# A change to a kernel

A Trainium2 kernel in raw Bass. Each change is traced through the code before it is run; then its result is given, and at the end why.

## The inputs

The reference program's inputs, by name, type and shape:

~~~text
L0_attn_x: float32 [4, 1024, 256]
L0_attn_in_proj_w: float32 [2176, 256]
L0_attn_conv_w: float32 [1024, 1, 4]
L0_attn_conv_b: float32 [1024]
L0_attn_A_param: float32 [16, 64, 64]
L0_attn_ln_w: float32 [1024]
L0_attn_ln_b: float32 [1024]
L0_attn_out_proj_w: float32 [256, 1024]
L0_ffn_router_weight: float32 [16, 256]
L0_ffn_e_bias: float32 [16]
L0_ffn_gate_w: float32 [16, 128, 256]
L0_ffn_up_w: float32 [16, 128, 256]
L0_ffn_down_w: float32 [16, 256, 128]
L0_ffn_sh_gate_w: float32 [256, 256]
L0_ffn_sh_up_w: float32 [256, 256]
L0_ffn_sh_down_w: float32 [256, 256]
~~~

## The kernel

This version passes the check below. Parts that the changes do not touch are left out, as marked.

~~~python
from contextlib import ExitStack
from dataclasses import dataclass, field
import math
import concourse.bass as bass
from concourse import mybir
P = 128
D = 256
KT = D // P
TOK = 4096
TILE = 512
SUB = TILE // P
NT = TOK // TILE
E = 16
SH = 2
NU = SH + E
GROUPS = 4
EPG = E // GROUPS
NB = TOK // P
GT = (3, 3, 2)
NG = len(GT)
TILE0 = [sum(GT[0:g]) for g in range(NG)]
GB = [SUB * n for n in GT]
GMAX = max(GB)
NP = NB // 2
PAIR0 = [2 * t for t in TILE0]
PAD = E * (P - 1)
BLOCKS = [sum(GB[0:g + 1]) for g in range(NG)]
TILES = -(-((4 * TOK + PAD + (E - 4) * (P - 1)) // P) // 4) * 4
READY = [(4 * P * n - PAD) // P // 4 * 4 for n in BLOCKS[0:-1]] + [TILES]
USED = [-(-((4 * P * n + PAD) // P) // 4) * 4 for n in BLOCKS[0:-1]] + [TILES]
TILE_AT = [0] + READY[0:-1]
RP = [(b - a) // 2 for a, b in zip(TILE_AT, READY)]
XQ = 4
YO = 4
GBUF = 4
REST_SCATTER = (2, 1, 1)
REST_GATHER = (0, 0, 0)
PIECES_W = [(0, SH), (SH, SH + 6), (SH + 6, SH + 11), (SH + 11, NU)]
FIRST_NORMALIZE = {("route", 5): 3, ("both", 6): 4, ("both", 8): 5, ("shared", 2): 6, ("shared", 3): 7}
SECOND_NORMALIZE = {("route", 1): 2, ("shared", 2): 3, ("both", 6): 4, ("both", 8): 5, ("route", 10): 6, ("shared", 4): 7}
HEAD = 7
START = HEAD - 1
AHEAD = 2
# ... lines 44 to 49 stand in the diff
LOGITS = ((0, 0), (1, 0), (0, 2 * P))
ROUND = 12582912.0
SENTINEL = -3.0e38
TAKEN = -2.0e38
LN_EPS = 1e-5
DI = 1024
CT = DI // P
NST = 64
HALF = P // 2
TAPS = 4
BATCH = 4
PAIRS = DI // 2
COL_Z, COL_BC, COL_CB = DI, 2 * DI, 2 * DI + P
NCOL = 2 * DI + 2 * P
MAX_RATE = 1.25
F32 = mybir.dt.float32
F32R = mybir.dt.float32r
U32 = mybir.dt.uint32
I32 = mybir.dt.int32
ALU = mybir.AluOpType
ACT = mybir.ActivationFunctionType
AX = mybir.AxisListType
def pairs_of_tiles(eng, body):
    for par in range(2):
        body(par, par)
    with eng.Fori(1, NT // 2 - 1) as i:
        for par in range(2):
            body(i * 2 + par, par)
    for par in range(2):
# ... lines 79 to 86 stand in the diff
    for r in range(0, 2 if fresh else 4):
        yield "shared", r
    for r in range(6, 10):
        yield "both", r
    for r in range(10, 12):
        yield "route", r
    if fresh:
        for r in range(2, 4):
            yield "shared", r
    else:
        yield "shared", 4
    for r in range(12, 16):
        yield "route", r
    if fresh:
        yield "shared", 4
    yield "shared", 5
    if fresh:
        for r in (10, 11):
            yield "shared", r
    for g in range(NG):
        for i in range(RP[g]):
            yield "routed", (g, i)
        if g == 0 and not fresh:
            for r in (10, 11):
                yield "shared", r
    for r in (12, 13, 14, 15):
        yield "shared", r
UNITS_OF = {"route": 0, "both": SH, "shared": SH, "routed": 1}
@dataclass
class Slot:
    event: int
    first: bool
    last: bool
    unit: int | None = None
    turns: list = field(default_factory=list)
    turn_h: int | None = None
    down: int | None = None
class Slots:
    def __init__(self, events):
        self.events = events
        self.slots, self.first, self.of_unit, self.units, self.of_output = [], {}, [], [], []
        outputs = [(kind, n) for kind, n in events if kind != "route"]
        for k in range(START, len(events)):
            kind, n = events[k]
            self.first[k] = len(self.slots)
            for u in range(max(1, UNITS_OF[kind])):
                slot = Slot(k, u == 0, u + 1 >= UNITS_OF[kind])
                if UNITS_OF[kind]:
                    slot.unit = len(self.units)
                    self.units.append((kind, n, u))
                    self.of_unit.append(len(self.slots))
                self.slots.append(slot)
        self.count = len(self.slots)
        for k in range(START + 1, len(events)):
            self.slots[self.turned_in(k)].turns.append(k)
        done = [s for s in self.slots if s.unit is not None and s.last]
        for yy, slot in enumerate(done):
            routed = self.units[slot.unit][0] == "routed"
            if routed:
                self.slots[self.of_unit[slot.unit] + TURN_H].turn_h = slot.unit
            at = self.of_unit[slot.unit] + (DOWN_ROUTED if routed else DOWN_SHARED)
            if at >= self.count:
                at = len(self.slots)
                self.slots.append(Slot(len(events), False, False))
            self.slots[at].down = yy
            self.of_output.append(slot.unit)
    def turned_in(self, k):
# ... lines 154 to 159 stand in the diff
    def put(self, name, shape, dt=F32, at=None):
        start = self.end if at is None else at
        size = (math.prod(shape[1:]) * 4 + 31) // 32 * 32
        if at is None:
            self.end += size
        self.of[name] = start
        return self.nc.alloc_sbuf_tensor_at(f"{self.label}_{name}", shape, dt, offset=start)
def ffn_stage(nc, whole, consts, label, base, banks, src, dst, scratch, w, shared_sems, nth, spots=None):
    ident, upper, ones_m = consts["ident"], consts["upper"], consts["ones"]
    places = Places(nc, label, base)
    def sb(name, shape, dt=F32):
        return places.put(name, shape, dt, spots and spots[name])
    def sem(name):
        if name not in shared_sems:
            shared_sems[name] = whole.enter_context(nc.semaphore(f"ffn_{name}"))
        return shared_sems[name]
    def sems(name, n):
        return [sem(f"{name}{i}") for i in range(n)]
    xT_ps, gu_ps, hT_ps, y_ps = banks
    fresh = nth == 0
    xT_bank = [xT_ps[:, 0], xT_ps[:, 1]] if fresh else [hT_ps[:, 0], xT_ps[:, 1]]
    hT_bank = [hT_ps[:, 0], hT_ps[:, 1]] if fresh else [hT_ps[:, 1], xT_ps[:, 0]]
    LAST = tuple(("shared", r) for r in (12, 13, 14, 15))
    EVENTS = list(ffn_events(fresh))
    OUTPUTS = [(kind, n) for kind, n in EVENTS if kind != "route"]
    def turned(k):
        return xT_bank[k % 2 if fresh or k >= HEAD else 0]
    wgu = sb("wgu", [P, E, KT, 2 * P])
    wd = sb("wd", [P, E, D])
    xq = sb("xq", [P, XQ, SUB, D])
    yo = sb("yo", [P, YO, TILE])
    xn = sb("xn", [P, NB, D])
    xin = sb("xin", [P, NT, SUB, D])
    gbuf = sb("gbuf", [P, GBUF, 4, D])
    xT = sb("xT", [P, 2, TILE])
    sg = sb("sg", [P, 2, 2 * P])
    h = sb("h", [P, 2, 2 * P])
    hT = sb("hT", [P, 4, 2 * P])
    wgu_sh = sb("wgu_sh", [P, SH, KT, 2 * P])
    wd_sh = sb("wd_sh", [P, SH, D])
    blank = gbuf[:, 0]
    score_of = [sb("score0", [P, GMAX * E]), sb("score1", [P, GMAX * E])]
    sc_of = sb("sc", [P, GMAX * E])
    pmax_of = sb("pmax", [P, GMAX * GROUPS * 2])
    pmin_of = sb("pmin", [P, GMAX * GROUPS * 2])
    top1_of = sb("top1", [P, GMAX * GROUPS])
    mid1_of = sb("mid1", [P, GMAX * GROUPS])
    mid2_of = sb("mid2", [P, GMAX * GROUPS])
    gsum_of = sb("gsum", [P, GMAX * GROUPS])
    grank_of = sb("grank", [P, GMAX * GROUPS])
    beats_of = sb("beats", [P, GMAX * GROUPS])
    gmask_of = sb("gmask", [P, GMAX * GROUPS], U32)
    seek_of = sb("seek", [P, GMAX * (E + 4)])
    found_of = sb("found", [P, GMAX * (E + 4)])
    top8_of = sb("top8", [P, GMAX * 8])
    mask_of = sb("mask", [P, GMAX * E])
    wt_of = sb("wt", [P, GMAX * E])
    tsum_of = sb("tsum", [P, GMAX])
# ... lines 218 to 225 left out
    half_neg = sb("half_neg", [P, SUB])
    idle = sb("idle", [P, 2 * NB])
    bn = sb("bn", [P, SUB, 6])
    mv = sb("mv", [P, NT, SUB, 2])
    var = sb("var", [P, NT, SUB])
    rstd = sb("rstd", [P, NT, SUB])
    nbias = sb("nbias", [P, NT, SUB])
    bounds = sb("bounds", [P, NG * 2 * E])
    sign = sb("sign", [P, NG * 2 * E])
    sizes = sb("sizes", [P, 2 * E])
    starts = sb("starts", [P, 2 * E])
    open_at, open_end, space, rest_of, limit, jump, leap = (sb(n, [P, E]) for n in
                                                            "open_at open_end space rest_of limit jump leap".split())
    seg_long, seg_short = sb("seg_long", [P, E, GB[0]]), sb("seg_short", [P, E, GB[2]])
    seg = [seg_long, seg_long, seg_short]
    rows = [sb(f"rows{g}", [P, GB[g], 4], U32) for g in range(NG)]
    w4 = [sb(f"w4_{g}", [P, GB[g], 4]) for g in range(NG)]
    e_of = sb("e_of", [P, 1])
    words = [sb(f"words{g}", [1, WORDS[g]], I32) for g in range(NG)]
    small_in = sem("small_in")
    w_in = sems("w_in", len(PIECES_W))
    init_done = sem("init_done")
    filled = sems("filled", NG)
    x_in = sems("x_in", NT)
    q_in = sems("q_in", XQ)
    var_ready = sem("var_ready")
    rstd_ready = sem("rstd_ready")
    nbias_ready = sem("nbias_ready")
    xn_ready = sem("xn_ready")
    xT_in_psum = sem("xT_in_psum")
    xT_ready = sem("xT_ready")
    logits_in_psum = sem("logits_in_psum")
    score_ready = sem("score_ready")
    mask_ready = sem("mask_ready")
    counts_in_psum = sem("counts_in_psum")
    counts_copied = sem("counts_copied")
    rows_ready = sem("rows_ready")
    weights_ready = sem("weights_ready")
    e_ready = sem("e_ready")
    words_in_psum = sem("words_in_psum")
    words_ready = sem("words_ready")
    scattered = sems("scattered", NG)
    slot_done = sem("slot_done")
    silu_done = sem("silu_done")
    gated = sem("gated")
    hT_copied = sem("hT_copied")
    part_out = sem("part_out")
    y_out = sem("y_out")
    yo_stored = sems("yo_stored", YO)
    gathered = sems("gathered", GBUF)
    combined = sem("combined")
    stored = sems("stored", NT)
    chain = sem("chain")
    xg, yg = scratch["xg"], scratch["yg"]
    src_v = src.rearrange("(t p s) d -> t p s d", p=P, s=SUB)
    dst_v = dst.rearrange("(t p s) d -> t p s d", p=P, s=SUB)
    xg_v, yg_v = (a.rearrange("(q p s) d -> q p s d", p=P, s=SUB) for a in (xg, yg))
    at_event = {e: k for k, e in enumerate(EVENTS)}
    FILL = [0] + [n // 4 for n in USED]
# ... lines 285 to 291 stand in the diff
    def routed_before(g):
        return sum(RP[0:g])
    def routed_pair(n):
        g = max(g for g in range(NG) if routed_before(g) <= n)
        return g, n - routed_before(g)
    def outputs_before(kinds, yy):
        return sum(kind in kinds for kind, _ in OUTPUTS[0:yy])
    SLOTS = Slots(EVENTS)
    UNITS = SLOTS.units
    def after_event(k):
        return START if k < START else k + 1
    def sync(sp, other):
        def load_weights(piece):
            a, b = PIECES_W[piece]
            to_gu, to_d = (wgu_sh, wd_sh) if piece == 0 else (wgu[:, a - SH:b - SH], wd[:, a - SH:b - SH])
            sp.dma_start(to_gu.rearrange("p n k c -> p n (k c)"), w["gate_up"][:, a:b, :]).then_inc(w_in[piece], 16)
            sp.dma_start(to_d[:], w["down"][:, a:b, :]).then_inc(w_in[piece], 16)
        def fill(g):
            for q in range(FILL[g], FILL[g + 1]):
                sp.dma_start(xg_v[q], blank).then_inc(filled[g], 16)
        def load_quad(load):
            for g in range(NG):
                if 2 * load == routed_before(g):
                    sp.wait_ge(scattered[g], 16 * 4 * GB[g] * (nth + 1))
            if load >= XQ:
                sp.wait_ge(slot_done, SLOTS.turned_in(at_event["routed", routed_pair(2 * (load - XQ) + 1)]) + 1)
            sp.dma_start(xq[:, load % XQ], xg_v[load]).then_inc(q_in[load % XQ], 16)
        def store_y(n):
            sp.wait_ge(y_out, n + 1)
            sp.dma_start(yg_v[n // 2][:, 2 * (n % 2):2 * (n % 2) + 2, :],
                         yo[:, n % YO, :].rearrange("p (s d) -> p s d", s=2)).then_inc(yo_stored[n % YO], 16)
        def store_tile(t):
            sp.wait_ge(combined, SUB * (t + 1))
            sp.dma_start(dst_v[t], xin[:, t]).then_inc(stored[t], 16)
        sp.dma_start(wr[:], w["router"]).then_inc(small_in, 16)
        sp.dma_start(bias[:], w["e_bias"].partition_broadcast(P)).then_inc(small_in, 16)
        def load_tiles(ts):
            for t in ts:
                sp.dma_start(xin[:, t], src_v[t]).then_inc(x_in[t], 16)
        if fresh:
            load_tiles(range(NT))
            load_weights(0)
        else:
            load_tiles(range(4))
            load_weights(0)
            yield
            load_tiles(range(4, NT - 1))
            yield
            load_tiles((NT - 1,))
        next(other, None)
        if fresh:
            sp.wait_ge(init_done, 5)
            fill(0)
        for piece in range(1, len(PIECES_W)):
            load_weights(piece)
# ... lines 347 to 361 stand in the diff
            if n == pairs - 16:
                next(other, None)
        next(other, None)
        for t in range(NT):
            if t >= TILE0[NG - 1] or ahead[t] == pairs:
                store_tile(t)
        for t in range(NT):
            sp.wait_ge(stored[t], 16)
    def gpsimd(pool, other):
        G = nc.gpsimd
        pool.wait_ge(consts["ready"], consts["count"])
        G.memset(half_neg[:], -0.5).then_inc(init_done, 1)
        G.memset(seg_long[:], 1.0).then_inc(init_done, 1)
        G.memset(seg_short[:], 1.0).then_inc(init_done, 1)
        G.memset(sign[:], 1.0).then_inc(init_done, 1)
        pool.wait_ge(init_done, 4)
        if fresh:
            G.memset(blank, 0.0).then_inc(init_done, 1)
        G.memset(seg_long[:, :, 0:1], 0.0).then_inc(init_done, 1)
        G.memset(seg_short[:, :, 0:1], 0.0).then_inc(init_done, 1)
        G.memset(sign[:, E - 1::E], 1.0 - E).then_inc(init_done, 1)
        pool.wait_ge(init_done, 7 + fresh)
        yield
        def rstd_of(t):
            pool.wait_ge(var_ready, t + 1)
            G.tensor_tensor(rstd[:, t], var[:, t], half_neg[:], ALU.pow).then_inc(rstd_ready, 1)
        rests = [0]
        def rest():
            G.tensor_tensor(idle[:, rests[0]:rests[0] + 1], ones_m[:, 0:1], half_neg[:, 0:1], ALU.pow)
            rests[0] += 1
        def scatter(g, b):
            if REST_SCATTER[g] and b and b % REST_SCATTER[g] == 0:
                rest()
            for k in range(4):
                G.indirect_dma_start(xg[0:USED[g] * P, :], bass.IndirectOffsetOnAxis(ap=rows[g][:, b, k:k + 1], axis=0),
                                     xn[:, SUB * TILE0[g] + b, :], None, bounds_check=USED[g] * P - 1,
                                     oob_is_err=False).then_inc(scattered[g], 16)
        def scatter_group(g):
            pool.wait_ge(rows_ready, g + 1)
            if fresh:
                pool.wait_ge(filled[g], 16 * (FILL[g + 1] - FILL[g]))
            for b in range(GB[g]):
                scatter(g, b)
                if fresh and g == 0 and b < 4:
                    rstd_of(4 + b)
                if not fresh and g == 0 and b in (1, 2, 4, 6):
                    rstd_of({1: 4, 2: 5, 4: 6, 6: 7}[b])
        def gather_group(g):
            upto = USED[g] // 2
            for s in range(YO):
                pool.wait_ge(yo_stored[s], 16 * len(range(s, upto, YO)))
            for b in range(GB[g]):
                n = SUB * TILE0[g] + b
                if n >= GBUF:
                    pool.wait_ge(combined, n - GBUF + 1)
                if REST_GATHER[g] and b and b % REST_GATHER[g] == 0:
                    rest()
                for k in range(4):
                    G.indirect_dma_start(gbuf[:, n % GBUF, k, :], None, yg[0:USED[g] * P, :],
                                         bass.IndirectOffsetOnAxis(ap=rows[g][:, b, k:k + 1], axis=0),
                                         bounds_check=USED[g] * P - 1,
                                         oob_is_err=False).then_inc(gathered[n % GBUF], 16)
                if g == NG - 1 and b in (2, 3, 4):
                    next(other, None)
        if fresh:
# ... lines 427 to 442 left out
    def scalar(act, other):
# ... lines 444 to 450 left out
        def take_xT(k):
            if k <= START:
                act.wait_ge(xT_in_psum, k + 1)
            A.copy(xT[:, k % 2], turned(k)).then_inc(xT_ready, 1)
        def squash(g):
# ... lines 456 to 460 left out
            A.activation(score_of[g % 2][:, 0:GB[g] * E], hT_bank[bank][:, col:col + GB[g] * E],
                         ACT.Sigmoid).then_inc(score_ready, 1)
        def silu(j):
            if UNITS[j][0] == "routed":
# ... lines 465 to 468 left out
        def take_y(yy):
            n = SLOTS.routed_before(SLOTS.of_output[yy])
# ... lines 471 to 473 left out
        if fresh:
# ... lines 475 to 482 left out
        if fresh:
            yield
        for k, (kind, n) in enumerate(EVENTS[0:START]):
            if fresh and n == 5:
                squash(0)
            take_xT(k + 1)
            if not fresh:
                yield
            if not fresh and n == 5:
                squash(0)
                yield
            if fresh and (kind, n) in FIRST_NORMALIZE:
                normalize(FIRST_NORMALIZE[kind, n])
            if n < 2 and not fresh:
                normalize(n + 1)
                yield
            if not fresh and (kind, n) in SECOND_NORMALIZE and n != 1:
                normalize(SECOND_NORMALIZE[kind, n])
        for s, slot in enumerate(SLOTS.slots):
            event = EVENTS[slot.event] if slot.event < len(EVENTS) else None
            if slot.first:
                if event in (("shared", 4), ("routed", (0, 0))):
                    next(other, None)
                if fresh and event in FIRST_NORMALIZE:
                    normalize(FIRST_NORMALIZE[event])
            act.wait_ge(slot_done, s + 1)
            if slot.unit is not None:
                silu(slot.unit)
            for k in slot.turns:
                take_xT(k)
            if slot.down is not None and OUTPUTS[slot.down][0] == "routed":
                take_y(slot.down)
            if slot.last:
# ... lines 516 to 519 left out
                if not fresh and event in SECOND_NORMALIZE:
# ... lines 521 to 523 left out
    def vector(dve, other):
# ... lines 525 to 550 left out
        def by_block(tile, g, c):
            return tile[:, 0:GB[g] * c].rearrange("p (s c) -> p s c", c=c)
        def by_group(tile, g):
            return tile[:, 0:GB[g] * E].rearrange("p (s g c) -> p s g c", g=GROUPS, c=EPG)
        def pair_of(tile, g):
            return tile[:, 0:GB[g] * GROUPS * 2].rearrange("p (s g c) -> p s g c", g=GROUPS, c=2)
        def route_group_sums(g):
# ... lines 558 to 561 left out
            link(V.tensor_tensor(by_block(sc_of, g, E), by_block(score_of[g % 2], g, E),
                                 bias[:].unsqueeze(1).broadcast_to([P, GB[g], E]), ALU.add))
# ... lines 564 to 570 left out
        def route_group_ranks(g):
# ... lines 572 to 574 left out
            link(V.tensor_copy(grank, later[:].unsqueeze(1).broadcast_to([P, GB[g], GROUPS])))
# ... lines 576 to 582 left out
            link(V.copy_predicated(seek[:, :, 0:E].rearrange("p s (g c) -> p s g c", c=EPG),
                                   gmask.unsqueeze(3).broadcast_to([P, GB[g], GROUPS, EPG]), by_group(sc_of, g)))
        def route_top_experts(g):
            new_chain()
            seek, found, top8 = by_block(seek_of, g, E + 4), by_block(found_of, g, E + 4), by_block(top8_of, g, 8)
            for s in range(GB[g]):
# ... lines 589 to 591 left out
            for s in range(GB[g]):
# ... lines 593 to 596 left out
        def copy_counts(g, k):
            dve.wait_ge(counts_in_psum, g + 1)
            V.tensor_copy(counts_of[:, 0:2 * GB[g] * E], turned(k)[:, 0:2 * GB[g] * E]).then_inc(counts_copied, 1)
            dve.wait_ge(counts_copied, g + 1)
        def place_bases(g):
            new_chain()
            tot = tot_of[:, 0:E * GB[g]].rearrange("p (e s) -> p e s", e=E)
            run = run_of[:, 0:E * GB[g]].rearrange("p (e s) -> p e s", e=E)
            total = counts_of[:, GB[g] * E:2 * GB[g] * E].rearrange("p (s e) -> p e s", e=E)
# ... lines 606 to 608 left out
            n = run[:, :, GB[g] - 1]
# ... lines 610 to 633 left out
            link(V.tensor_tensor(run, run, open_at[:].unsqueeze(2).broadcast_to([P, E, GB[g]]), ALU.add))
        def place_rows(g):
            new_chain()
            run = run_of[:, 0:E * GB[g]].rearrange("p (e s) -> p s e", e=E)
            slot, s8, n = by_block(sc_of, g, E), by_block(s8_of, g, 8), 4 * GB[g]
            past, over = by_block(tot_of, g, E), by_block(found_of, g, E)
            s0, s1, s2 = (si_of[:, i * n:(i + 1) * n] for i in range(3))
            def each(of):
                return of[:].unsqueeze(1).broadcast_to([P, GB[g], E])
# ... lines 643 to 653 left out
            for s in range(GB[g]):
# ... lines 655 to 670 left out
        def name_tiles(g):
# ... lines 672 to 679 left out
            if g < NG - 1:
# ... lines 681 to 684 left out
        def route_weights(g):
            new_chain()
            wt, tsum = by_block(wt_of, g, E), tsum_of[:, 0:GB[g]]
# ... lines 688 to 692 left out
            V.tensor_tensor(wt, wt, tsum.unsqueeze(2).broadcast_to([P, GB[g], E]), ALU.mult).then_inc(weights_ready, 1)
            dve.wait_ge(weights_ready, g + 1)
        def order_weights(g, ks):
            new_chain()
            same, slot, s8 = by_block(tot_of, g, E), by_block(sc_of, g, E), by_block(s8_of, g, 8)
            for k in ks:
                link(V.tensor_tensor(same, slot, s8[:, :, k:k + 1].broadcast_to([P, GB[g], E]), ALU.is_equal))
                link(V.tensor_tensor(same, same, by_block(wt_of, g, E), ALU.mult))
                link(V.tensor_reduce(w4[g][:, :, k], same, AX.X, ALU.add))
        def gate(j):
            dve.wait_ge(silu_done, j + 1)
            if UNITS[j][0] == "routed":
# ... lines 705 to 709 left out
        def take_hT(s, j):
            dve.wait_ge(slot_done, s + 1)
            V.tensor_copy(hT[:, j % 4], hT_bank[SLOTS.routed_before(j) % 2][:, 0:2 * P]).then_inc(hT_copied, 1)
# ... lines 713 to 718 left out
        def combine(g, b):
            n = SUB * TILE0[g] + b
            r = n // 2
            new_chain()
            dve.wait_ge(part_out, outputs_before(("both", "shared"), [m for _, m in OUTPUTS].index(r)) + 1)
            dve.wait_ge(gathered[n % GBUF], 64 * (nth * NB // GBUF + n // GBUF + 1))
            for k in range(4):
                ins = V.scalar_tensor_tensor(out=xin[:, n // SUB, n % SUB, :], in0=gbuf[:, n % GBUF, k, :],
                                             scalar=w4[g][:, b, k:k + 1], in1=xin[:, n // SUB, n % SUB, :],
                                             op0=ALU.mult, op1=ALU.add)
                if k < 3:
                    link(ins)
            ins.then_inc(combined, 1)
# ... lines 732 to 752 left out
        dve.wait_ge(init_done, 7 + fresh)
        dve.wait_ge(small_in, 32)
        def first_duties(kind, n):
            if (kind, n) == ("shared", 0):
# ... lines 757 to 759 left out
            if (kind, n) == ("shared", 1):
# ... lines 761 to 763 left out
            if (kind, n) == ("both", 6):
                statistics(6)
            if (kind, n) == ("both", 7):
                shift_of(5)
                statistics(7)
            if (kind, n) == ("both", 8):
                route_piece(0, 8)
            if (kind, n) == ("both", 9):
# ... lines 772 to 776 left out
            if (kind, n) == ("shared", 2):
                route_piece(1, 1)
            if (kind, n) == ("shared", 3):
# ... lines 780 to 783 left out
            if (kind, n) == ("shared", 4):
                route_piece(1, 7)
            if (kind, n) == ("shared", 5):
                route_piece(1, 8)
            if (kind, n) == ("shared", 10):
                route_piece(1, 9)
        def second_duties(kind, n):
# ... lines 791 to 793 left out
            if (kind, n) == ("shared", 0):
                route_piece(0, 7)
            if (kind, n) == ("shared", 1):
                statistics(4)
            if (kind, n) == ("shared", 2):
                statistics(5)
            if (kind, n) == ("shared", 3):
                shift_of(4)
                route_piece(0, 8)
            if (kind, n) == ("both", 6):
                route_piece(0, 9)
                statistics(6)
            if (kind, n) == ("both", 7):
                shift_of(5)
                statistics(7)
            if (kind, n) == ("both", 9):
                shift_of(6)
            if (kind, n) == ("route", 11):
                shift_of(7)
                route_piece(1, 0)
                route_piece(1, 1)
            if (kind, n) == ("shared", 4):
                route_piece(1, 2)
            if (kind, n) == ("route", 15):
                route_piece(1, 5)
                route_piece(1, 6)
            if (kind, n) == ("shared", 5):
                route_piece(1, 7)
            if (kind, n) == ("routed", (0, 0)):
                route_piece(1, 8)
                route_piece(1, 9)
        statistics(0)
        if fresh:
            statistics(1)
            normalize(0)
            statistics(2)
            normalize(1)
            normalize(2)
            statistics(3)
            shift_of(3)
        else:
            yield
            shift_of(0)
            yield
            statistics(1)
            yield
            shift_of(1)
            statistics(2)
            yield
            shift_of(2)
            yield
            statistics(3)
            yield
            shift_of(3)
            route_piece(0, 0)
            yield
            route_piece(0, 1)
            yield
            route_piece(0, 2)
            yield
        def after(k):
            kind, n = EVENTS[k]
            for g in range(NG):
                if (kind, n) == COUNT_AT[g]:
                    copy_counts(g, after_event(k))
                if (kind, n) == PACK_AT[g]:
                    copy_words(g, after_event(k))
            if fresh:
                first_duties(kind, n)
            else:
# ... lines 864 to 874 stand in the diff
                next(other, None)
        for k in range(START):
            if fresh and EVENTS[k] == ("route", 5):
                for i in range(3):
                    route_piece(0, i)
            after(k)
        for s, slot in enumerate(SLOTS.slots):
            if slot.first and EVENTS[slot.event] == ("routed", (0, 0)):
                next(other, None)
            if slot.unit is not None:
                gate(slot.unit)
            if slot.turn_h is not None:
# ... lines 887 to 892 stand in the diff
            combine(2, b)
            next(other, None)
    def tensor(pe, other):
        T = nc.tensor
        def turn_x(k):
            kind, n = EVENTS[k]
            if kind == "routed":
                load = (routed_before(n[0]) + n[1]) // 2
                pe.wait_ge(q_in[load % XQ], 16 * (load // XQ + 1))
                of = [xq[:, load % XQ, 2 * (n[1] % 2) + s, :] for s in range(2)]
            else:
                pe.wait_ge(xn_ready, SUB * (n // 2 + 1))
                of = [xn[:, 2 * n + s, :] for s in range(2)]
            for g in range(NG):
                if k - 2 == count_event[g]:
                    pe.wait_ge(counts_copied, g + 1)
                if k - 2 == pack_event[g]:
                    pe.wait_ge(words_ready, g + 1)
            for s in range(2):
                for d in range(KT):
                    c = (2 * d + s) * P
                    last = T.transpose(turned(k)[:, c:c + P], of[s][:, d * P:(d + 1) * P], ident[:])
            return last
        def x_of(k, s, d):
            c = (2 * d + s) * P
            return xT[:, k % 2, c:c + P]
        def router(k, r):
            pe.wait_ge(xT_ready, k + 1)
            g = group_of_pair(r)
            if r == PAIR0[2]:
                pe.wait_ge(score_ready, 1)
            bank, col = LOGITS[g]
            col += 2 * (r - PAIR0[g]) * E
            for s in range(2):
                for d in range(KT):
                    last = T.matmul(hT_bank[bank][:, col + s * E:col + (s + 1) * E], x_of(k, s, d), wr[:, d, :],
                                    start=(d == 0), stop=(d == KT - 1))
            return last
        def weight(of, e):
            if isinstance(e, int):
                return of[:, e, :]
            return of[:, bass.ds(e, 1), :].rearrange("p o c -> p (o c)")
        def gate_up(j, k, experts):
            pe.wait_ge(xT_ready, k + 1)
            if j >= 2:
                pe.wait_ge(gated, j - 1)
            if UNITS[j][0] == "routed":
                for s in range(2):
                    for d in range(KT):
                        last = T.matmul(gu_ps[:, j % 2, s * 2 * P:(s + 1) * 2 * P], x_of(k, s, d),
                                        weight(wgu[:, :, d, :], experts[s]), start=(d == 0), stop=(d == KT - 1))
            else:
                for half in range(2):
                    for d in range(KT):
                        last = T.matmul(gu_ps[:, j % 2, half * 2 * P:(half + 1) * 2 * P],
                                        wgu_sh[:, experts[0], d, half * P:(half + 1) * P],
                                        xT[:, k % 2, 2 * d * P:2 * (d + 1) * P], start=(d == 0), stop=(d == KT - 1))
            return last
        def turn_h(j):
            n = SLOTS.routed_before(j)
            pe.wait_ge(gated, j + 1)
            if n >= 2:
                pe.wait_ge(hT_copied, n - 1)
            for s in range(2):
                last = T.transpose(hT_bank[n % 2][:, s * P:(s + 1) * P], h[:, j % 2, s * P:(s + 1) * P], ident[:])
            return last
        def down(yy, experts):
            j = SLOTS.of_output[yy]
            if UNITS[j][0] == "routed":
                pe.wait_ge(hT_copied, SLOTS.routed_before(j) + 1)
            else:
                pe.wait_ge(gated, j + 1)
            if yy >= 2:
                if OUTPUTS[yy - 2][0] == "routed":
                    pe.wait_ge(y_out, outputs_before(("routed",), yy - 1))
                else:
                    pe.wait_ge(part_out, outputs_before(("both", "shared"), yy - 1))
            kind = UNITS[j][0]
            units = [j] if kind == "routed" else [j - 1, j]
            for s in range(2):
                for i in units:
                    last = T.matmul(y_ps[:, yy % 2, s * D:(s + 1) * D], hT[:, i % 4, s * P:(s + 1) * P],
                                    weight(wd if kind == "routed" else wd_sh, experts[i][s]), start=(i == units[0]), stop=(i == units[-1]))
            return last
        def count(g, k):
            pe.wait_ge(mask_ready, g + 1)
            m, n = mask_of[:, 0:GB[g] * E], GB[g] * E
            T.matmul(turned(k)[:, 0:n], upper[:], m, start=True, stop=True)
            T.matmul(turned(k)[:, n:2 * n], ones_m[:], m, start=True, stop=True).then_inc(counts_in_psum, 1)
        def pack(g, k):
            pe.wait_ge(e_ready, g + 1)
            T.matmul(turned(k)[0:1, 0:WORDS[g]], e_of[:], consts["nibble"][:, 0:WORDS[g]],
                     start=True, stop=True).then_inc(words_in_psum, 1)
        def load_word(g, q):
            return pe.value_load(words[g][0:1, q:q + 1], min_val=0, max_val=(1 << 4 * PER) - 1)
        count_event, pack_event = ([after_event(at_event[e]) for e in at] for at in (COUNT_AT, PACK_AT))
        pe.wait_ge(consts["ready"], consts["count"])
        pe.wait_ge(small_in, 32)
        turn_x(0).then_inc(xT_in_psum, 1)
        if not fresh:
            yield
        for k, (kind, n) in enumerate(EVENTS[0:START]):
            early = n == 5 or not fresh
            if early:
                router(k, n).then_inc(logits_in_psum, 1)
            turn_x(k + 1).then_inc(xT_in_psum, 1)
            if not fresh:
                yield
            if not early:
                router(k, n).then_inc(logits_in_psum, 1)
        experts, word = {}, {}
        for s, slot in enumerate(SLOTS.slots):
            k = slot.event
            kind, n = EVENTS[k] if k < len(EVENTS) else (None, None)
            j = slot.unit
            if slot.first:
                for g in range(NG):
                    if k == count_event[g]:
                        pe.wait_ge(xT_ready, k + 1)
                        count(g, k)
                    if k == pack_event[g]:
                        pe.wait_ge(xT_ready, k + 1)
                        pack(g, k)
            if kind == "routed" and n == (0, 0):
                pe.wait_ge(score_ready, NG)
# ... lines 1018 to 1025 stand in the diff
                if j == 0:
                    pe.wait_ge(w_in[0], 32)
                if kind == "routed":
                    g, i = n
                    if i == 0:
                        pe.wait_ge(words_ready, g + 1)
                        word[g, 0] = load_word(g, 0)
                    ex = [(word[g, (2 * i + s) // PER] >> (4 * ((2 * i + s) % PER))) & 15 for s in range(2)]
                else:
                    ex = [UNITS[j][2]] * 2
                last = gate_up(j, k, ex)
# ... lines 1037 to 1046 stand in the diff
    return dict(sync=sync, gpsimd=gpsimd, scalar=scalar, vector=vector, tensor=tensor, places=places,
                stored=stored, yo_stored=yo_stored, part_out=part_out)
def attn_stage(nc, whole, consts, label, first, banks, src, dst, scratch, w, used):
    ident = consts["ident"]
    places = Places(nc, label, first["places"].end)
    old = first["places"].of
    def sb(name, shape, dt=F32, over=None, skip=0):
        return places.put(name, shape, dt, None if over is None else old[over] + skip)
    def sem(name):
        return whole.enter_context(nc.semaphore(f"{label}_{name}"))
    xu_ps, zy_ps, mm_ps, y_ps = banks
    K = 1024
    win_hi = sb("win_hi", [P, KT, NCOL], F32R, "wgu")
    xs = sb("xs", [P, 2, CT, TILE], F32, "wgu", 18 * K)
    win_lo = sb("win_lo", [P, KT, NCOL], F32R, "wgu", 50 * K)
    wout = sb("wout", [P, CT, 2, D], F32R, "wgu", 68 * K)
    x_ln = sb("x_ln", [P, SUB, D], F32, "wgu", 84 * K)
    xn = sb("xn", [P, SUB, D], F32, "wgu", 88 * K)
    bo_hi = sb("bo_hi", [P, 2, SUB, P], F32R, "xn", 20 * K)
    bo_lo = sb("bo_lo", [P, 2, SUB, P], F32R, "xn", 24 * K)
    X_hi = sb("X_hi", [P, DI], F32R, "xn", 28 * K)
    xT_lo = sb("xT_lo", [P, 2, KT, TILE], F32R, "xin")
    g = sb("g", [P, 4, TILE], F32, "xin", 8 * K)
    bc = sb("bc", [P, 2, TILE], F32, "xin", 16 * K)
    S = sb("S", [P, DI], F32, "xin", 20 * K)
    S_split = sb("S_split", [P, DI], F32R, "xin", 24 * K)
    sz = sb("sz", [P, DI], F32, "xin", 28 * K)
    ynT_hi = sb("ynT_hi", [P, CT, P], F32R, "gbuf")
    ynT_lo = sb("ynT_lo", [P, CT, P], F32R, "gbuf", 4 * K)
    x_res = sb("x_res", [P, SUB, D], F32, "gbuf", 8 * K)
    m_hi = sb("m_hi", [P, 2, SUB, P], F32R, "xT")
    m_lo = sb("m_lo", [P, 2, SUB, P], F32R, "xT", 4 * K)
    yn = sb("yn", [P, DI], F32, "xT", 8 * K)
    X_lo = sb("X_lo", [P, DI], F32R, "xT", 12 * K)
    c_twice = sb("c_twice", [P, 2, TILE], F32R, "score0")
    c_rest = sb("c_rest", [P, 2, TILE], F32R, "score0", 4 * K)
    tap0 = sb("tap0", [P, TILE], F32, "score0", 8 * K)
    m_full = sb("m_full", [P, SUB, P], F32, "score0", 10 * K)
    rows_a = sb("rows_a", [P, CT * NST + 2 * NST], F32, "gbuf", 4 * K)
    xT_hi = sb("xT_hi", [P, 2, KT, TILE], F32R)
    raw = sb("raw", [P, 2, TAPS - 1 + TILE])
    taps = sb("taps", [P, CT, TAPS])
    vecs = sb("vecs", [P, 3, CT])
    bias_out = sb("bias_out", [P, D])
    rate = sb("rate", [P, 1])
    tab = sb("tab", [P, 4, P])
    chunk_decay = sb("chunk_decay", [P, 1])
    causal = sb("causal", [P, P], I32)
    flag_f = sb("flag_f", [P, 2])
    flag = sb("flag", [P, 1], I32)
    half_neg = sb("half_neg", [P, SUB])
    bn = sb("bn", [P, SUB, 6])
    mv = sb("mv", [P, SUB, 2])
    var = sb("var", [P, SUB])
    rstd = sb("rstd", [P, SUB])
    zeros = sb("zeros", [P, TAPS - 1])
    expo = raw[:].rearrange("p a t -> p (a t)")[:, 0:4 * P].rearrange("p (i t) -> p i t", i=4)
    ones = raw[:].rearrange("p a t -> p (a t)")[:, 4 * P:5 * P]
    carry = sb("carry", [P, CT, TAPS - 1])
# ... lines 1106 to 1144 left out
    def sync(sp, after_it):
# ... lines 1146 to 1157 left out
        for i, name in enumerate(("conv_b", "ln_w", "ln_b")):
# ... lines 1159 to 1378 left out
    def scalar(act, after_it):
# ... lines 1380 to 1454 left out
        for n in range(YO):
            act.wait_ge(first["yo_stored"][n], 16 * len(range(n, sum(RP), YO)))
# ... lines 1457 to 1486 left out
        def tile(t, par):
            nx = 1 - par
            for q in range(SUB):
                c = SUB * t + q
                late = q == 0 and more(t, 1)
                if not (isinstance(c, int) and c == 0) and not late:
# ... lines 1493 to 1504 left out
                if late and not (isinstance(c, int) and c == 0):
# ... lines 1506 to 1554 left out
    def vector(dve, after_it):
# ... lines 1556 to 1644 left out
        for n in range(YO):
            dve.wait_ge(first["yo_stored"][n], 16 * len(range(n, sum(RP), YO)))
# ... lines 1647 to 1689 left out
        def tile(t, par):
            nx = 1 - par
            for q in range(SUB):
# ... lines 1693 to 1695 left out
                late = q == 0 and more(t, 1)
                if not start and not late:
# ... lines 1698 to 1739 left out
                if not start and late:
# ... lines 1741 to 1781 left out
    def tensor(pe, after_it):
# ... lines 1783 to 1798 left out
        def project_bc(t, par):
            for i, col in enumerate((COL_BC, COL_CB)):
# ... lines 1801 to 1895 left out
        def tile(t, par):
            nx = 1 - par
            for q in range(SUB):
# ... lines 1899 to 1901 left out
                late = q == 0 and more(t, 1)
                if not start and not late:
# ... lines 1904 to 1942 left out
                if not start and late:
# ... lines 1944 to 1993 left out
    spots.update(xin=attn["xs"], xn=attn["g"], xT=attn["x_ln"], wgu=attn["win_lo"], wd=attn["win_hi"], xq=attn["m_hi"],
                 yo=attn["c_twice"], gbuf=attn["bo_hi"], sg=attn["xT_lo"] + 4 * K, h=attn["xT_lo"] + 6 * K,
                 hT=attn["xT_hi"] + 4 * K, wgu_sh=attn["tap0"], wd_sh=first["wd_sh"])
# ... lines 1997 to 2011 left out
def program(nc, x, in_proj, out_proj, conv_w, conv_b, ln_w, ln_b, A, A_pairs, gate_up, down, router, e_bias, out):
    def scratch(name, shape):
        return nc.dram_tensor(name, shape, F32, kind="Internal").ap()
    x1, x2 = scratch("x1", [TOK, D]), scratch("x2", [TOK, D])
    ffn_w = dict(gate_up=gate_up, down=down, router=router, e_bias=e_bias)
    attn_w = dict(in_proj=in_proj, out_proj=out_proj, conv_w=conv_w, conv_b=conv_b, ln_w=ln_w, ln_b=ln_b, A=A,
                  A_pairs=A_pairs)
    with ExitStack() as whole:
# ... lines 2020 to 2022 left out
        row_no, nibble = const("row_no", [P, NG]), const("nibble", [P, max(WORDS)])
# ... lines 2024 to 2035 left out
        for g in range(NG):
# ... lines 2037 to 2054 left out
        def all_stages(eng, name):
            last = f2[name](eng, iter(()))
            middle = at[name](eng, last)
            for _ in f1[name](eng, middle):
                pass
            for _ in middle:
                pass
            for _ in last:
                pass
        with nc.Block() as block:
            @block.sync
            def _(sp):
                all_stages(sp, "sync")
            @block.gpsimd
            def _(pool):
                all_stages(pool, "gpsimd")
            @block.scalar
            def _(act):
                all_stages(act, "scalar")
            @block.vector
            def _(dve):
                all_stages(dve, "vector")
            @block.tensor
            def _(pe):
                all_stages(pe, "tensor")
def kernel(**inputs):
# ... lines 2081 to 2094 left out
    down = np.concatenate([i[ffn + "sh_down_w"].reshape(D, SH, P).transpose(1, 0, 2), i[ffn + "down_w"]])
    arrays = dict(
# ... lines 2097 to 2106 left out
        down=down.transpose(2, 0, 1),
# ... lines 2108 to 2119 left out
~~~

## The check

Each version is built for the chip and then run in the instruction-level simulator with its race detector on. The run must end, and the outputs must be finite and agree with the reference within bounds. A version can fail by a data race, a semaphore race, a deadlock, NaN or inf, wrong values, a read of memory that it has not written, or a refusal by the build. The simulator fills memory that was never written with NaN and refuses most reads of bytes that still belong to an earlier tile.

## Change 1, to the kernel above

~~~diff
--- before.py
+++ after.py
@@ -44,6 +44,7 @@
 TURN_H = 2
 DOWN_ROUTED = 4
 DOWN_SHARED = 3
+COMBINE = 4
 DIRECT = 3
 PER = 6
 WORDS = [(2 * n + PER - 1) // PER for n in RP]
@@ -79,8 +80,6 @@
         body(NT - 2 + par, par)
 def more(t, ahead):
     return not isinstance(t, int) or t + ahead < NT
-def combine_at(g, b):
-    return USED[g] // 2 + 4 + 8 * b // 5
 def ffn_events(fresh):
     for r in range(0, 6):
         yield "route", r
@@ -154,6 +153,13 @@
         return max(self.first[k] - AHEAD, 0)
     def routed_before(self, j):
         return sum(kind == "routed" for kind, _, _ in self.units[0:j])
+    def of_pair(self, n):
+        return [self.of_unit[j] for j, (kind, _, _) in enumerate(self.units) if kind == "routed"][n]
+    def combine(self, g, b):
+        return self.of_pair(USED[g] // 2 - 1) + DOWN_ROUTED + COMBINE + 8 * b // 5
+    def stored_ahead_of(self, g, b):
+        late = [n for n in range(sum(RP)) if self.of_pair(n) + DOWN_ROUTED >= self.combine(g, b) + 1]
+        return late[0] if late else sum(RP)
 class Places:
     def __init__(self, nc, label, base):
         self.nc, self.label, self.end, self.of = nc, label, base, {}
@@ -285,7 +291,7 @@
     FINAL = [("shared", 14), ("shared", 15)]
     ROUTES = [(k, n) for k, (kind, n) in enumerate(EVENTS) if kind in ("route", "both")]
     COUNT_AT = [("shared", 0) if fresh else ("route", 5), ("route", 15), ("routed", (0, 5))]
-    PACK_AT = [("both", 6) if fresh else ("shared", 3), ("shared", 5) if fresh else ("routed", (0, 1)), ("routed", (0, 9))]
+    PACK_AT = [("both", 6) if fresh else ("shared", 3), ("shared", 5) if fresh else ("routed", (0, 1)), ("routed", (0, 11))]
     shifted = DIRECT if fresh else 0
     def group_of_pair(r):
         return max(g for g in range(NG) if PAIR0[g] <= r)
@@ -347,15 +353,16 @@
         if fresh:
             fill(1)
             fill(2)
-        for q in range(XQ):
+        pairs = sum(RP)
+        early = (DOWN_ROUTED + AHEAD) // 2
+        for q in range(XQ + early):
             load_quad(q)
-        pairs = sum(RP)
-        ahead = [min(combine_at(group_of_pair(2 * t), SUB * (t + 1) - 1 - 2 * PAIR0[group_of_pair(2 * t)]) + 3, pairs)
+        ahead = [SLOTS.stored_ahead_of(group_of_pair(2 * t), SUB * (t + 1) - 1 - 2 * PAIR0[group_of_pair(2 * t)])
                  for t in range(TILE0[NG - 1])]
         for n in range(pairs):
             store_y(n)
-            if n % 2 == 0 and XQ + n // 2 < pairs // 2:
-                load_quad(XQ + n // 2)
+            if n % 2 == 0 and XQ + early + n // 2 < pairs // 2:
+                load_quad(XQ + early + n // 2)
             for t in range(TILE0[NG - 1]):
                 if ahead[t] == n:
                     store_tile(t)
@@ -864,11 +871,6 @@
                 second_duties(kind, n)
             if kind == "routed" and n[0] == 0 and n[1] > 0:
                 route_piece(2, n[1] - 1)
-            if kind == "routed":
-                for g in range(NG - 1):
-                    for b in range(GB[g]):
-                        if combine_at(g, b) == routed_before(n[0]) + n[1]:
-                            combine(g, b)
             if (kind, n) in FINAL:
                 combine(2, FINAL.index((kind, n)))
             if (kind, n) in (("routed", (2, RP[2] - 10)), ("routed", (2, RP[2] - 2))) + LAST[1:]:
@@ -887,6 +889,10 @@
                 take_hT(s, slot.turn_h)
             if slot.down is not None and OUTPUTS[slot.down][0] != "routed":
                 take_part(s, slot.down)
+            for g in range(NG - 1):
+                for b in range(GB[g]):
+                    if SLOTS.combine(g, b) == s:
+                        combine(g, b)
             if slot.last:
                 after(slot.event)
         for b in range(len(FINAL), GB[2]):
@@ -1018,8 +1024,12 @@
                 next(other, None)
                 for piece in range(1, len(PIECES_W)):
                     pe.wait_ge(w_in[piece], 32)
+            if slot.down is not None:
+                last = down(slot.down, experts)
             if slot.turn_h is not None:
                 last = turn_h(slot.turn_h)
+            for ahead in slot.turns:
+                last = turn_x(ahead)
             if kind in ("route", "both") and slot.first:
                 last = router(k, n)
             if j is not None:
@@ -1037,10 +1047,6 @@
                 experts[j] = ex
                 if kind == "routed" and (2 * n[1] + 2) % PER == 0 and n[1] + 1 < RP[n[0]]:
                     word[n[0], (2 * n[1] + 2) // PER] = load_word(n[0], (2 * n[1] + 2) // PER)
-            if slot.down is not None:
-                last = down(slot.down, experts)
-            for ahead in slot.turns:
-                last = turn_x(ahead)
             last.then_inc(slot_done, 1)
             if slot.last and (kind, n) in LAST[1:]:
                 next(other, None)
~~~

### Trace

1. The hunks.
- `COMBINE = 4`: a new constant.
- `combine_at` is removed.
- `Slots.of_pair`, `combine`, `stored_ahead_of`: slot indices for the combines, pair indices for `store_tile`.
- `PACK_AT[2]` moves from `("routed", (0, 9))` to `(0, 11)`: `e_ready`, `words_in_psum`, `words_ready`, bank `turned(k)`.
- Sync: `load_quad` runs `early` quads sooner (`xq`, `q_in`, `slot_done`, `scattered`); `ahead` is recomputed (`combined`).
- Vector: combines of groups 0 and 1 leave `after`.
- Vector: they enter the slot loop (`gathered`, `part_out`, `combined`).
- Tensor: `down` and `turn_x` move to the front of a slot, ahead of `router` and `gate_up` (`y_ps`, `xT_bank`, `xT_ready`).
- Tensor: their old place is removed, so `slot_done` rides on another instruction.

2. Numbers. `GB = [12, 12, 8]`, `PAD = 2032`, `READY = [32, 80, 156]`, `USED = [64, 112, 156]`, `RP = [16, 24, 38]`: 78 pairs, 39 quads. `early = (4 + 2) // 2 = 3`. Fresh events: route 0..5 are k = 0..5, shared 0 and 1 are 6 and 7, both 6..9 are 8..11, route 10 is 12, route 11 is 13, shared 2 is 14. With `START = 6` the first slots are k6: 0, k7: 2, k8: 4, k9: 6, k10: 8, k11: 10, k12: 12, k13: 13, k14: 14. `turned_in(k) = first[k] - 2`. Unit j sits in slot j up to 11. Shared downs are at last slot + 3: yy 0..5 in slots 4, 6, 8, 10, 12, 14.

3. Combine slots. `combine(0, b) = of_pair(31) + 8 + 8b//5`, pair positions 39 to 56; `combine(1, b)` runs from 63 to 80. Positions 78 and 79 are shared 12, 80 and 81 shared 13, so slot 80 exists. `combine(2, 0)` follows shared 14 at position 83. The 24 combines stay in block order, each once, so `combined` counts as before.

4. `ahead`. The first n with n + 4 ≥ c + 1 is c − 3. Tile 0 (b = 3, c = 43) gives 40; the rest give 47, 53, 64, 71, 77. Can `store_tile(0)` block SP against its own combine? It follows `store_y(40)`; the gather needs `yo_stored` through pair 31, already issued. DVE slot 43 needs `slot_done` for slot 43, whose `down(39)` waits on `y_out` of pair 37, well behind the stores. Tile 5 follows `store_y(77)`, and 77 ≠ `pairs`, so it is stored once.

5. `load_quad`. Load 6 waits for the slot that turns pair 5, position 3, which holds no routed `down` and needs no store. In the loop, after `store_y(n)`, load 7 + n/2 waits for the turn of pair n + 7, position n + 5. That slot's `down(n + 1)` needs `y_out` ≥ n, met already, and its turn needs quad n/2 + 3, issued earlier. The overwrite guard on `xq[:, load % XQ]` is unchanged. The last load is 38 at n = 62. Load 20 now waits on `scattered[2]` after `store_y(26)` instead of `store_y(32)`; the GpSimd order of `scatter_group(2)` and `gather_group(0)` is in lines 427 to 442, left out.

6. `PACK_AT[2]`. `pack` runs at the head of the slot of `(0, 12)` after `pe.wait_ge(xT_ready, k + 1)`. `turn_x(k + 2)` in the same slot waits `words_ready` ≥ 3. `copy_words` is issued on DVE at the end of the slot before and depends on `pack`, which PE issues first. No cycle, and `words[2]` is first read at pair 40.

7. `down` first. It reads `experts[i]` of units at least three slots old, so the entries exist. It keeps its waits on `hT_copied` or `gated`, and on `y_out` or `part_out` for `y_ps[:, yy % 2]`. `gate(4)`, which can reuse `hT[:, 0]`, follows `silu(4)` and so `slot_done` ≥ 5. The increment now sits on `router` or `gate_up`; the Trainium skill, "PSUM — Partial Sum Buffer", states that matmuls start and complete in program order, so it still covers the slot's earlier `down` and transposes.

8. `turn_x` before `router` and `gate_up`. `turn_x(k)` writes `turned(k)`, bank `k % 2`. ScalarE reads that bank in `A.copy(xT[:, k % 2], turned(k)).then_inc(xT_ready, 1)`. `turn_x` has no wait on `xT_ready`; its waits are `q_in` or `xn_ready`, `counts_copied` and `words_ready`. What keeps `turn_x(k)` off the bank until `take_xT(k - 2)` is done? The need is `xT_ready` ≥ k − 1 seen by PE.
- Slot 0: `turn_x(7)`; `router(5)` waited for 6. Met.
- Slot 2: `turn_x(8)`; `gate_up(0, 6)` waited for 7. Met.
- Slots 4, 6, 8, 10: `turn_x(9..12)`; the `gate_up` two slots before waited for 8, 9, 10, 11. Met.
- Slot 11: `turn_x(13)`; `gate_up(10, 11)` waited for 12. Met.
- Slot 12: `turn_x(14)` needs 13. In the old order `router(12, 10)` came first with `pe.wait_ge(xT_ready, k + 1)`, that is 13. That wait now stands after the transposes.

9. Is there another path for slot 12? `take_xT(12)` is issued on ScalarE in slot 10, after `silu(10)`. PE's waits between its own `turn_x(12)` and `turn_x(14)`, besides the `xT_ready` 12 of `router(11, 9)` in slot 10:
- Slot 10, `gate_up(10, 11)`: `xT_ready` 12 and `gated` 9.
- Slot 11, `turn_x(13)`: `xn_ready` 24, met by `normalize(5)`, issued at the head of ScalarE's slot 8.
- Slot 11, `gate_up(11, 11)`: `xT_ready` 12, which is `take_xT(11)` of slot 8, and `gated` 10, which is `gate(9)` behind `silu(9)` of slot 9.
- Slot 12, `down(4)`: `gated` 10 again, and `part_out` 3, from `take_part` in DVE slot 8.
- Slot 12, `turn_x(14)`: `xn_ready` 8. `count_event[0]` is 7 and `pack_event[0]` is 9, so k − 2 = 12 matches neither, and the events of groups 1 and 2 lie later.

The newest ScalarE instruction known to PE is `silu(9)`, earlier than `take_xT(12)`. So the transposes into `xT_ps[:, 0]` and the ScalarE copy out of the same bytes have no order between them. The same page states that two engines on one bank and quadrant at once is a collision, with no arbitration.

10. The pattern repeats wherever two single-slot events are adjacent: route 12 to 15 and the routed pairs. In a routed slot s, `turn_h` waits for `gate` of unit s − 2, whose `silu` precedes `take_xT` in ScalarE's slot s − 2, so it does not cover the copy. In the routed slots, outside those that open with `count` or `pack`, only `down`'s wait on `y_out` reaches a later ScalarE instruction, and the first routed slots have no such wait.

11. Weighing. Steps 3 to 7 close, apart from the unseen GpSimd order in step 5, which could matter only after pair 26. Nothing new is allocated and no operand changes engine, so the build should accept the kernel. The missing order in step 9 holds on every schedule and comes in slot 12 of the first stage, ahead of all routed work. The forecast is a data race on `xT_ps[:, 0]` between `turn_x(14)` and `take_xT(12)`.

Verdict before the run: it fails with a data race (chance of passing: 4 in 100).

### Result

The version failed with a data race.

~~~text
PsumBankConflict: PSUM bank conflict (core 0): PE WRITE(ps0) and the earlier Activation READ(ps0) both use PSUM bank 0, partitions 0-31, and nothing orders them: the earlier instruction is Activation instruction #38 and engine PE is only synchronized with Activation instructions through #36.
Prior Instruction I-4730 : ACT TensorCopy out=[dt.float32@f1_xT_98_set:[[1024, 128], [1, 512]]] in=[dt.float32@ps0_set:[[1024, 128], [1, 512]]]  update:S[ffn_xT_ready]++1
Current Instruction I-12102 :  PE Matmult wait:S[ffn_xn_ready]>=8 out=[dt.float32@ps0_set:[[1024, 128], [1, 128]]] in=[dt.float32@ident_set:[[128, 128], [1, 128]], dt.float32@f1_xn_95_set+1024:[[8192, 128], [1, 128]]] start_tensor_calc=True stop_tensor_calc=True is_transpose=True tile_size=(128, 128) tile_position=(0, 0) 
~~~

## Trying a fix

Step 9 found it: the message's PE write into bank 0 is `turn_x(14)` (`ffn_xn_ready`>=8), the Activation read is `take_xT(12)`, #38 against #36. Each `turn_x(ahead)` needs `xT_ready` >= `ahead - 1`; waiting in the loop also mends step 10's slots and keeps the new order.

~~~diff
--- before.py
+++ after.py
@@ -1030,4 +1030,5 @@
                 last = turn_h(slot.turn_h)
             for ahead in slot.turns:
+                pe.wait_ge(xT_ready, ahead - 1)
                 last = turn_x(ahead)
             if kind in ("route", "both") and slot.first:
~~~

`take_xT(ahead - 2)` is increment number `ahead - 1` and is issued in an earlier ScalarE slot, so the wait closes the race without a cycle. The SBUF side holds: `slot_done` rides on the later `router` or `gate_up`, so the next `take_xT` cannot overwrite `xT` too soon. What remains is a hidden fault, likely only in left-out lines: the GpSimd order against `scattered[2]`, or `e_ready` against `PACK_AT[2]`. A pass is likelier. Chance of passing: 83 in 100.

The patched version passed the check.

The run confirms that the added wait closes the reported race and that no second fault shows in the simulator; the patched version was not run on a chip. The patch cures the fault and keeps the new order. It gives up only the overlap of `turn_x` with the copy out of its own bank. The forecast's "issued in an earlier ScalarE slot" is false for turns 7 and 8: `take_xT(5)` and `take_xT(6)` are issued in the prologue.

## Why change 1 failed

The rule that decides the case comes from the message and the Trainium skill, "PSUM — Partial Sum Buffer": two engines on one bank and quadrant at once are not arbitrated and raise a collision error, and a colliding read mostly gets wrong data. Before the change the `pe.wait_ge(xT_ready, k + 1)` of `router` or `gate_up`, issued ahead of the transposes in the same slot, protected the bank. A chip would be harmed whenever the copy runs late (not run).

The trace in hindsight. Step 8 decided it, finding that slot 12 lost the wait for 13, and step 9 ruled out the other paths; both hold. Step 5 rested on the left-out GpSimd order of `scatter_group(2)` and `gather_group(0)`; the patched version differs from the failing one only by the new wait and passed, so that doubt is closed for the simulator. The loop positions in step 5 are false for part of the second stage, where shared 10 and 11 stand between pairs 15 and 16: after `store_y(10)`, load 12 waits for the slot that turns pair 17, and that slot holds `down(15)`, not `down(11)`. It needs `y_out` of pair 13, whose `yo` buffer was last stored by `store_y(9)`, so no deadlock follows. Step 9 placed `silu`, `gate` and `take_part` waits from partly left-out bodies; the message agrees that PE was not synchronized as far as the copy. The repeats named in step 10 were not reported, the run stopping first; the wait in the turns loop covers them.

To carry over. When a reorder moves a PSUM writer ahead of its neighbours on TensorE, list the waits those neighbours used to put in front of it, and check for each slot spacing that the writer still follows the completion of the bank's previous reader.
